# A change to a kernel

A Trainium2 kernel in raw Bass. Each change is traced through the code before it is run; then its result is given, and at the end why.

## The inputs

From the reference program:

~~~python
kernel_name = 'mk_adaln_d1_jaxref_r4_93bb07'
~~~

The reference program's inputs, by name, type and shape:

~~~text
L0_attn_x: float32 [4, 1024, 256]
L0_attn_Wq: float32 [256, 256]
L0_attn_Wk: float32 [256, 256]
L0_attn_Wv: float32 [256, 256]
L0_attn_Wo: float32 [256, 256]
L0_ffn_gate_w: float32 [16, 256]
L0_ffn_w_gate: float32 [16, 256, 128]
L0_ffn_w_up: float32 [16, 256, 128]
L0_ffn_w_down: float32 [16, 128, 256]
L0_ffn_ws_gate: float32 [256, 128]
L0_ffn_ws_up: float32 [256, 128]
L0_ffn_ws_down: float32 [128, 256]
L0_c: float32 [4, 256]
L0_wmod: float32 [256, 1536]
~~~

## The kernel

This version passes the check below. Parts that the changes do not touch are left out, as marked.

~~~python
from contextlib import ExitStack
import concourse.bass as bass
from concourse import mybir
ALU = mybir.AluOpType
ACT = mybir.ActivationFunctionType
AX = mybir.AxisListType
F32 = mybir.dt.float32
BF16 = mybir.dt.bfloat16
I32 = mybir.dt.int32
U32 = mybir.dt.uint32
ds = bass.ds
SP, PE = mybir.EngineType.SP, mybir.EngineType.PE
P = 128
MASKED = -1e30
# ... lines 15 to 21 stand in the diff
    NE, _, M = w_gate.shape
    H, SINKS, WINDOW = 16, 4, 128
    DH = D // H
    SCALE = DH ** -0.5
    TOPK, ROUTE_SCALE = 2, 2.5
    C = D // P
    CH = H // C
    HG = H // 4
    TPB = T // P
    TILES = B * TPB
    GROUP = 4
    GPB = TPB // GROUP
    CAP = B * T // P + 1
# ... lines 35 to 47 stand in the diff
        def sb(name, shape, dt=F32):
            return ctx.enter_context(nc.sbuf_tensor(name, shape, dt))
        def sem(name):
            return ctx.enter_context(nc.semaphore(name))
        slots = nc.dram_tensor("slots", (ROWS, DX), F32, kind="Internal").ap()
        ys = nc.dram_tensor("ys", (TOPK * B * T + NPAD * P, D), F32, kind="Internal").ap()
        mod_rows_out = nc.dram_tensor("mod_rows_out", (B, 4 * D), F32, kind="Internal").ap()
        bank = [ctx.enter_context(nc.psum_tensor(f"bank{i}", [P, 512], F32)) for i in range(8)]
        ident = sb("ident", [P, P])
        ident_b = sb("ident_b", [P, P], BF16)
        before_b = sb("before_b", [P, P], BF16)
        ones_b = sb("ones_b", [P, P], BF16)
# ... lines 60 to 65 left out
        expert_row = sb("expert_row", [P, NE])
# ... lines 67 to 71 left out
        h_flat = h_sb[:].rearrange("p j d -> p (j d)")
# ... lines 73 to 85 left out
        w_gu = sb("w_gu", [P, NE * C * 2 * M])
# ... lines 87 to 92 left out
        wmod_flat = wmod_sb[:].rearrange("p c n -> p (c n)")
        kt_bd = wmod_flat[:, 0:H * P].rearrange("p (c i n) -> p c i n", c=C, i=CH)
        mod_col = sb("mod_col", [P, 2 * C * B])
        GA, SB_, CB, GB = range(4)
# ... lines 97 to 104 left out
        xs = sb("xs", [P, TILES * D])
# ... lines 106 to 146 left out
        sg = sb("sg", [P, UNROLL, M])
        act_sb = sb("act_sb", [P, UNROLL, M])
        act_t = sb("act_t", [P, UNROLL, P])
        logit = sb("logit", [P, TPB, NE])
        top_v = sb("top_v", [P, TPB, 8])
        top_i = sb("top_i", [P, TPB, 8], U32)
        top_if = sb("top_if", [P, GROUP, TOPK])
# ... lines 154 to 160 stand in the diff
        slot_i = sb("slot_i", [P, TOPK, TPB], I32)
        val_all = sb("val_all", [P, TOPK, TILES])
        e_neg = sb("e_neg", [P, TOPK * TILES])
# ... lines 164 to 183 stand in the diff
        xt = p_flat[:, 0:UNROLL * DX].rearrange("p (k d) -> p k d", d=DX)
# ... lines 185 to 194 stand in the diff
        col_ready mod_out mod_in sm_gate_ps sm_gate_sb
        sm_veps sm_rs sm_xnr sm_chain sm_hr sm_proj sm_vps sm_kqr sm_vr sm_log sm_sub sm_exp sm_ptp sm_ptr
        sm_ops sm_or sm_otp sm_otr sm_out sm_done
        at_ch at_xn at_xnt at_h at_q at_k at_v at_qs at_ks at_vs at_log at_sub
        at_exp at_pt at_pts at_o at_on at_ot at_ots at_out at_x
# ... lines 200 to 216 stand in the diff
            return mod_bc[:, ds(b * (4 * D) + kind * D, n * D)]
        class Chain:
            def __init__(self, eng, s, i=0, per=0, at=0):
                self.eng, self.s, self.i, self.per, self.n = eng, s, i, per, at
            def done(self, ins, alone=False):
                ins.then_inc(self.s, 1)
                self.n += 1
                wait = wait_apart if alone else type(self.eng).wait_ge
                wait(self.eng, self.s, self.i * self.per + self.n)
        def wait_apart(eng, s, value):
            eng.wait_ge(s, value)
            if not isinstance(value, int):
                eng.sem_inc(S["waited_apart"], 1)
        def pad_rows(j):
            return pads[:, 2 * j:2 * j + DX]
        def pad_experts(eng, engine, first):
            rows = nc.values_load_multi_w_load_instructions(
                misc[0:1, first:first + NE // 2], (engine,), min_val=0, max_val=ROWS - P,
                skip_runtime_bounds_check_because="a count of at most all tokens, on its expert's first row")[1]
# ... lines 236 to 242 stand in the diff
            return nc.values_load_multi_w_load_instructions(
                tab[0:1, ds(first, n)], (engine,), min_val=0, max_val=top,
                skip_runtime_bounds_check_because="the experts' numbers and tiles are clamped where the table is made")[1]
        block = ctx.enter_context(nc.Block())
        @block.sync
        def _(sp):
# ... lines 249 to 259 left out
            for b in range(B):
                dst = xs[:, b * TPB * D:(b + 1) * TPB * D].rearrange("p (j d) -> p j d", d=D)
                sp.dma_start(dst, x[b].rearrange("(j p) d -> p j d", p=P)).then_inc(ld_x[b], 16)
                if b == 0:
                    sp.dma_start(w_route[:, :, NE:NE + M], chunks(ws_gate)).then_inc(S["ld_ws"], 16)
                    sp.dma_start(w_route[:, :, NE + M:NR], chunks(ws_up)).then_inc(S["ld_ws"], 16)
# ... lines 266 to 269 left out
            for b in range(B):
                sp.dma_start(mod_bc[:, b * 4 * D:(b + 1) * 4 * D],
                             mod_rows_out[b:b + 1, :].to_broadcast([P, 4 * D])).then_inc(S["mod_in"], 16)
            sp.wait_ge(S["sm_done"], 1)
            for b in range(B):
                sp.wait_ge(ld_x[b], 16)
# ... lines 276 to 278 left out
            gu = w_gu[:].rearrange("p (c e m) -> p e c m", c=C, m=2 * M)
            for n, w in enumerate((w_gate, w_up)):
                for c in range(C):
                    sp.dma_start(gu[:, :, c, n * M:(n + 1) * M],
# ... lines 283 to 285 left out
            sp.wait_ge(S["const"], N_CONST)
            for s in range(SPARE):
                r = (NE * CAP + s) * P
                sp.dma_start(slots[r:r + P, :], pad_rows(NE + s)).then_inc(S["pad_dmas"], 16)
            sp.wait_ge(S["tables"], 1)
            pad_experts(sp, SP, 0)
            sp.wait_ge(S["tables"], 2)
            last4, fours = tile_count(sp)
            sp.wait_ge(S["pad_dmas"], 16 * (SPARE + NE))
            for s in scattered:
# ... lines 296 to 301 stand in the diff
                    rows = table(SP, TABLE + t, UNROLL, ROWS - P)
                if n > 0:
# ... lines 304 to 309 stand in the diff
                for k in range(UNROLL):
                    wait_apart(sp, ex_tr_ps[k], n)
                    wait_apart(sp, row_ready[k], n)
                    load(rows[k], k)
# ... lines 314 to 342 stand in the diff
            c.done(pool.memset(ident[:], 0.0))
            c.done(pool.affine_select(out=ident[:], in_=ident[:], pattern=[[-1, P]], compare_op=ALU.not_equal,
                                        fill=1.0, base=0, channel_multiplier=1))
            c.done(pool.memset(minus_half[:], -0.5))
            c.done(pool.memset(head_block[:], 1.0))
            c.done(pool.affine_select(out=head_block[:], in_=head_block[:], pattern=[[-SINKS, H]],
                                      compare_op=ALU.is_ge, fill=0.0, base=0, channel_multiplier=1))
            c.done(pool.affine_select(out=head_block[:], in_=head_block[:], pattern=[[SINKS, H]],
                                      compare_op=ALU.is_ge, fill=0.0, base=SINKS - 1, channel_multiplier=-1))
            c.done(pool.memset(own_rows[:], 1.0))
            c.done(pool.affine_select(out=own_rows[:], in_=own_rows[:], pattern=[[-DH, CH]],
                                      compare_op=ALU.is_ge, fill=0.0, base=0, channel_multiplier=1))
            c.done(pool.affine_select(out=own_rows[:], in_=own_rows[:], pattern=[[DH, CH]],
                                      compare_op=ALU.is_ge, fill=0.0, base=DH - 1, channel_multiplier=-1))
            c.done(pool.tensor_copy(ident_b[:], ident[:]))
            c.done(pool.memset(small_mask_b[:], 0.0))
            c.done(pool.affine_select(out=small_mask_b[:], in_=small_mask_b[:],
                                      pattern=[[-SINKS, B], [0, H], [-1, SINKS]], compare_op=ALU.is_ge,
                                      fill=MASKED, base=0, channel_multiplier=1))
            c.done(pool.affine_select(out=small_mask_b[:], in_=small_mask_b[:],
                                      pattern=[[SINKS, B], [0, H], [0, SINKS]], compare_op=ALU.is_ge,
# ... lines 364 to 368 left out
            c.done(pool.affine_select(out=causal_b[:], in_=causal_b[:], pattern=[[-1, P]], compare_op=ALU.is_ge,
                                      fill=MASKED, base=0, channel_multiplier=1))
            c.done(pool.memset(pick_rows[:], 0.0))
            c.done(pool.affine_select(out=pick_rows[:], in_=pick_rows[:], pattern=[[-1, B], [0, SINKS]],
                                      compare_op=ALU.not_equal, fill=1.0, base=0, channel_multiplier=1))
            c.done(pool.memset(before_b[:], 0.0))
            c.done(pool.affine_select(out=before_b[:], in_=before_b[:], pattern=[[-1, P]], compare_op=ALU.is_ge,
                                      fill=1.0, base=0, channel_multiplier=1))
            c.done(pool.memset(ones_b[:], 1.0))
            c.done(pool.memset(v_aug[:], 1.0))
            c.done(pool.memset(counted_b[:], 0.0))
            c.done(pool.memset(pads[:, 0:D], 0.0))
            c.done(pool.memset(pads[:, D:], -1.0))
            c.done(pool.iota(token2[:], pattern=[[2 * P, TILES]], base=0, channel_multiplier=2,
                             allow_small_or_imprecise_dtypes=True))
            c.done(pool.iota(pads[:, D::2], pattern=[[P, NPAD]], base=TOPK * B * T - 1, channel_multiplier=1,
                             allow_small_or_imprecise_dtypes=True))
            c.done(pool.memset(ones_row[:], 1.0))
            c.done(pool.iota(expert_no[:], pattern=[[1, NE]], base=0, channel_multiplier=0,
# ... lines 388 to 397 stand in the diff
                pool.tensor_tensor(rstd[:, r], veps[:, r], minus_half[:, r], ALU.pow).then_inc(S["ln_rstd"], 1)
            def scatter(j):
                for k in range(TOPK):
# ... lines 401 to 411 left out
            for b in range(B):
                rsqrt(b, 1, NORMED[1])
                if b > 0:
                    pool.wait_ge(S["slots_ready"], b * GPB)
# ... lines 416 to 418 left out
                pool.tensor_tensor(wsd_gated[:], wsd_sb[:], mbc(b, GB), ALU.mult).then_inc(S["wsd_ready"], 1)
                if b > 0:
                    scatter(GROUP + 2)
                    scatter(GROUP + 3)
# ... lines 423 to 425 left out
                pool.wait_ge(S["slots_ready"], b * GPB + 1)
# ... lines 427 to 430 left out
            pool.wait_ge(S["slots_ready"], B * GPB)
            for j in range(GROUP, TPB):
                scatter(j)
            pool.wait_ge(S["tables"], 2)
            last4, fours = tile_count(pool)
# ... lines 436 to 453 stand in the diff
            act.dma_start(wmod_sb[:], w_mod.rearrange("(c p) n -> p c n", p=P)).then_inc(S["ld_wmod"], 16)
            for b in range(B):
                act.dma_start(sm_q[b * SINKS:(b + 1) * SINKS, :], x[b, T - P - SINKS:T - P, :])\
# ... lines 457 to 464 left out
            act.activation(sm_p[:], sm_p[:], ACT.Exp, scale=SCALE).then_inc(S["sm_exp"], 1)
# ... lines 466 to 469 left out
            act.wait_ge(S["const"], N_CONST)
# ... lines 471 to 480 left out
            def at_exp(b, g):
                act.wait_ge(S["at_sub"], b * (HG + 1) + g + 1)
                if g == HG:
                    act.activation(p_sink[:], p_sink[:], ACT.Exp, scale=SCALE).then_inc(S["at_exp"], 1)
# ... lines 485 to 497 left out
            def second_keys(b, heads):
                for i in heads:
                    last = act.activation(kt_bd[:, 1, i, :], bank[4][:, 2 * P:3 * P], ACT.Copy,
                                          scale=own_rows[:, i:i + 1])
# ... lines 502 to 553 left out
            act.wait_ge(S["tables"], 1)
            pad_experts(act, mybir.EngineType.Activation, NE // 2)
            act.activation(e_neg[:], val_all[:].rearrange("p k t -> p (k t)"), ACT.Exp, scale=-1.0)\
                .then_inc(S["e_ready"], 1)
            act.activation(silu_first[:], ones_row[0:1, 0:1], ACT.Silu)
            act.wait_ge(S["tables"], 2)
            last4, fours = tile_count(act)
            def ex_h(k, n):
                act.wait_ge(ex_tr_ps[k], n)
                copy(ht[:, k, :, :].rearrange("p c n -> p (c n)"), bank[k % 2][:, 0:D]).then_inc(ex_ht[k], 1)
            def ex_weights(k, e):
                copy(w_now[:, k % 2, :, :], w_gu[:].rearrange("p (c n) -> p c n", c=C)[:, :, ds(e, 2 * M)])\
                    .then_inc(ex_w[k], 1)
# ... lines 567 to 572 stand in the diff
            ex_weights(0, e[0])
            ex_h(0, 1)
            for t in range(SURE):
                k, n = t % UNROLL, t // UNROLL + 1
                if k == UNROLL - 1:
                    e = table(ACTE, t + 1, UNROLL, (NE - 1) * 2 * M)
# ... lines 579 to 584 stand in the diff
                for k in range(UNROLL - 1):
                    ex_weights(k + 1, e[k])
                    ex_h(k + 1, n)
                    ex_s(k, n)
# ... lines 589 to 602 stand in the diff
            def transpose(o, i):
                n = i.shape[0]
                return nc.tensor.transpose(o, i, ident[0:n, 0:n])
# ... lines 606 to 617 left out
            for s in range(2 * C):
                for k in range(C):
                    last = mm(bank[2][:, s * B:(s + 1) * B], wmod_sb[:, k, s * P:(s + 1) * P], cond_t[:, k, :],
# ... lines 621 to 653 left out
            pe.wait_ge(S["const"], N_CONST)
# ... lines 655 to 752 left out
            def gate_up(b, j, first=False):
# ... lines 754 to 757 left out
                for k in range(C):
                    last = mm(bank[1][:, 0:NR], ht[:, (j - 1) % UNROLL, k, :], w_route[:, k, :],
# ... lines 760 to 766 left out
            def down(b, j, first=False):
# ... lines 768 to 770 left out
                if not first or j >= 4:
                    pe.wait_ge(S["y_added"], b * TPB + j - 3)
                if j == 2 or j == GROUP + 2:
                    pe.wait_ge(S["rank_read"], b * GPB + j // GROUP)
                mm(bank[3][:, 0:D], act_t[:, (j - 3) % UNROLL, :], wsd_gated[:], start=True, stop=True)\
# ... lines 776 to 785 stand in the diff
                for i in range(GROUP - 1):
                    last = mm(bank[3][:, D + (i + 1) * NE:D + GROUP * NE], ones_b[:],
                              mask_b[:, i:i + 1, :].to_broadcast([P, GROUP - 1 - i, NE]), start=False,
                              stop=(i == GROUP - 2), skip_group_check=True)
# ... lines 790 to 850 left out
            down(B, 0)
            act_tr(B, 1)
# ... lines 853 to 860 stand in the diff
            def ex_tr(k, n):
                pe.wait_ge(xt_in[k], n * 16)
# ... lines 863 to 865 left out
            def ex_gu(k, n):
                pe.wait_ge(ex_ht[k], n)
                for half in range(2):
                    for c in range(C):
                        last = mm(bank[2 + k % 2][:, half * P:(half + 1) * P],
                                  w_now[:, k % 2, c, half * M:(half + 1) * M],
                                  ht[:, k, c, :], start=(c == 0), stop=(c == C - 1))
                last.then_inc(ex_gu_ps[k], 1)
            def ex_dn(k, e, n):
                pe.wait_ge(ex_act_sb[k], n)
                mm(bank[6 + k % 2][:, 0:D], act_t[:, k, :], w_dn[:, ds(e, D)], start=True, stop=True)\
                    .then_inc(ex_y_ps[k], 1)
            e = table(PE, 0, UNROLL, (NE - 1) * 2 * M)
            ex_tr(0, 1)
# ... lines 880 to 885 stand in the diff
                if k == 0 and t > 0:
                    e = table(PE, t, UNROLL, (NE - 1) * 2 * M)
            with pe.Fori(SURE // UNROLL, fours) as u:
                e = table(PE, u * UNROLL - 1, UNROLL + 1, (NE - 1) * 2 * M)
# ... lines 890 to 894 left out
            e = table(PE, last4 * UNROLL + UNROLL - 1, 1, (NE - 1) * 2 * M)
            ex_dn(UNROLL - 1, e[0], fours)
        @block.vector
        def _(dve):
# ... lines 899 to 901 left out
            def at_norm(b, at):
                at.done(v.bn_stats(at_stats[:], xcols(b * TPB + TPB - 1)), alone=True)
                at.done(v.bn_aggr(at_mv[:], at_stats[:]))
                v.tensor_scalar(at_rs[:, 0:1], at_mv[:, 1:2], EPS, None, ALU.add).then_inc(S["ln_veps"], 1)
            def at_xn(b):
                dve.wait_ge(S["ln_rstd"], norm_no(b, "a"))
                v.tensor_scalar(at_xn_sb[:], xcols(b * TPB + TPB - 1), at_mv[:, 0:1], at_rs[:, 1:2], ALU.subtract,
                                ALU.mult).then_inc(S["at_xn"], 1)
            def at_modulate(b):
                dve.wait_ge(S["at_xnt"], b + 1)
                for k in range(C):
                    v.tensor_scalar(at_ht[:, k, :], bank[7][:, k * P:(k + 1) * P],
                                    mod_col[:, ds(b + (C + k) * B, 1)], mod_col[:, ds(b + k * B, 1)],
                                    ALU.mult, ALU.add).then_inc(S["at_h"], 1)
            def at_keys(b):
                dve.wait_ge(S["at_k"], b + 1)
                v.tensor_tensor(kt_bd[:, 0, :, :], bank[5][:, 0:P].unsqueeze(1).to_broadcast([P, CH, P]),
                                own_rows[:].unsqueeze(2).to_broadcast([P, CH, P]), ALU.mult).then_inc(S["at_ks"], 1)
# ... lines 920 to 922 left out
            def at_less_max(b, g, at):
# ... lines 924 to 927 left out
                v.tensor_scalar(less_max[:, hs], m_all[:, hs], -SCALE, None, ALU.mult).then_inc(S["at_sub"], 1)
# ... lines 929 to 937 left out
            def at_add(b, at):
# ... lines 939 to 941 left out
                v.tensor_tensor(tail, tail, o_g[:], ALU.add).then_inc(S["at_x"], 1)
            def norm_stats(b, n, ln):
                r = range(TPB)[NORMED[n]]
                for j in r:
                    v.bn_stats(st[:, j, :], xcols(b * TPB + j)).then_inc(S["ln_ch"], 1)
# ... lines 947 to 954 left out
            def h_tile(b, j, first):
                dve.wait_ge(S["ln_rstd"], norm_no(b, 0 if j < 2 else 1 if j < TPB - 1 else 2))
                v.scalar_tensor_tensor(centred[:, j % 2, :], xcols(b * TPB + j), mv[:, j, 0:1], mbc(b, CB),
                                       ALU.subtract, ALU.mult).then_inc(S["h_cent"], 1)
                if not first:
                    dve.wait_ge(scattered[j // 2], b * (2 * 16 * TOPK))
                wait_apart(dve, S["h_cent"], b * TPB + j + 1)
                v.scalar_tensor_tensor(h_sb[:, j, 0:D], centred[:, j % 2, :], rstd[:, j:j + 1], mbc(b, SB_),
                                       ALU.mult, ALU.add).then_inc(S["h_ready"], 1)
            def activation(b, j):
                k = (j - 1) % TPB
                dve.wait_ge(S["tanh_ready"], b * TPB + j)
                v.scalar_tensor_tensor(act_sb[:, k % UNROLL, :], sg[:, k % UNROLL, :], 1.0, bank[1][:, NE + M:NR],
                                       ALU.add, ALU.mult).then_inc(S["act_ch"], 1)
                v.tensor_scalar(logit[:, k, :], bank[1][:, 0:NE], SATURATED, None, ALU.min)\
                    .then_inc(S["lg_ready"], 1)
                wait_apart(dve, S["act_ch"], b * TPB + j)
                v.scalar_tensor_tensor(act_sb[:, k % UNROLL, :], bank[1][:, NE:NE + M], 0.5,
                                       act_sb[:, k % UNROLL, :], ALU.mult, ALU.mult).then_inc(S["act_ready"], 1)
                wait_apart(dve, S["lg_ready"], b * TPB + j)
                v.max(top_v[:, k, :], logit[:, k, :]).then_inc(S["top_ch"], 1)
                wait_apart(dve, S["top_ch"], b * (2 * TPB) + 2 * j - 1)
                v.max_index(top_i[:, k, :], top_v[:, k, :], logit[:, k, :]).then_inc(S["top_ch"], 1)
            def add_y(b, j):
                dve.wait_ge(S["y_ps"], b * TPB + j - 2)
                x = xcols(b * TPB + j - 3)
                v.tensor_tensor(x, x, bank[3][:, 0:D], ALU.add).then_inc(S["y_added"], 1)
            def chosen(b, j):
                first = b * TPB + j - GROUP
                g = 1 if j == 0 else 0
                r = slice(g * GROUP, (g + 1) * GROUP)
                rt = Chain(dve, S["rt_ch"], b, GPB * RT_CH, -g * RT_CH)
                dve.wait_ge(S["top_ch"], b * (2 * TPB) + 2 * j)
                v.tensor_copy(val_all[:, :, ds(first, GROUP)], top_v[:, r, 0:TOPK].rearrange("p t k -> p k t"))\
                    .then_inc(S["rt_ch"], 1)
                rt.n += 1
                rt.done(v.tensor_copy(top_if[:], top_i[:, r, 0:TOPK]))
                for n in range(TOPK):
                    rt.done(v.tensor_tensor(hot[:, n, :, :], expert_no[:].unsqueeze(1).to_broadcast([P, GROUP, NE]),
                                            top_if[:, :, n:n + 1].to_broadcast([P, GROUP, NE]), ALU.is_equal))
                for col, src in ((D, token2[:, ds(first, GROUP)]), (D + 1, top_if[:, :, 0])):
                    v.tensor_copy(h_sb[:, r, col], src).then_inc(S["rt_ch"], 1)
                    rt.n += 1
                v.tensor_tensor(mask_b[:], hot[:, 0, :, :], hot[:, 1, :, :], ALU.add).then_inc(S["masks"], 1)
                dve.wait_ge(S["masks"], b * GPB + 1 - g)
                rt.done(v.tensor_reduce(mask_sum[:], mask_b[:].rearrange("p t e -> p e t"), AX.X, ALU.add))
# ... lines 1001 to 1008 stand in the diff
                wait_apart(dve, S["y_ps"], b * TPB + j - 2)
                v.tensor_tensor(place[:], bank[3][:, D:D + GROUP * NE].rearrange("p (t e) -> p t e", e=NE),
                                expert_row[:].unsqueeze(1).to_broadcast([P, GROUP, NE]), ALU.add)\
# ... lines 1012 to 1014 left out
            def placed(b, j, rt):
                g = 1 if j == 1 else 0
                dve.wait_ge(S["rank_read"], b * GPB + 1 - g)
                for n in range(TOPK):
                    rt.done(v.tensor_tensor(at_place[:, n, :, :], place[:], hot[:, n, :, :], ALU.mult))
                rt.done(v.tensor_reduce(slot_f[:], at_place[:], AX.X, ALU.add))
                r = slice(g * GROUP, (g + 1) * GROUP)
# ... lines 1022 to 1026 left out
            v.tensor_scalar(sm_rstd[:, 0:1], sm_mv[:, 1:2], EPS, None, ALU.add).then_inc(S["sm_veps"], 1)
# ... lines 1028 to 1036 left out
            for k in range(C):
                view = bank[0][:, k * 2 * NB:(k + 1) * 2 * NB].rearrange("p (n b i) -> p n b i", n=2, b=B)
                for b in range(B):
                    v.tensor_scalar(sm_h[:, k, :, b, :], view[:, :, b, :],
                                    mod_col[:, (C + k) * B + b:(C + k) * B + b + 1],
                                    mod_col[:, k * B + b:k * B + b + 1], ALU.mult, ALU.add).then_inc(S["sm_hr"], 1)
# ... lines 1043 to 1064 left out
            dve.wait_ge(S["const"], N_CONST)
# ... lines 1066 to 1073 left out
            dve.wait_ge(S["const"], N_CONST)
# ... lines 1075 to 1091 left out
            dve.wait_ge(ld_x[0], 16)
            at, ln = Chain(dve, S["at_ch"]), Chain(dve, S["ln_ch"])
# ... lines 1094 to 1105 left out
            v.tensor_tensor(sm_x1, sm_x1, sm_q, ALU.add).then_inc(S["sm_done"], 1)
            dve.wait_ge(S["mod_in"], 16 * B)
            dve.wait_ge(S["ld_ws"], 48)
            for b in range(B):
# ... lines 1110 to 1115 left out
                if not first:
                    rt = chosen(b, 0)
# ... lines 1118 to 1144 left out
                if b + 1 < B:
                    dve.wait_ge(ld_x[b + 1], 16)
                    at_norm(b + 1, at)
                    norm_stats(b + 1, 0, ln)
                rt = chosen(b, 4)
# ... lines 1150 to 1160 left out
                placed(b, 5, rt)
# ... lines 1162 to 1173 left out
            rt = chosen(B, 0)
            ranked(B, 1, rt)
            placed(B, 1, rt)
# ... lines 1177 to 1215 stand in the diff
                dve.wait_ge(ex_silu[k], n)
                v.tensor_tensor(act_t[:, k, :], bank[2 + k % 2][:, P:2 * P], sg[:, k, :], ALU.mult)\
                    .then_inc(ex_act_sb[k], 1)
            def ex_y(k, n, stored):
                dve.wait_ge(ex_y_ps[k], n)
                if stored is not None:
                    dve.wait_ge(y_out[k], stored * 16)
                v.tensor_copy(y_sb[:, k, :], bank[6 + k % 2][:, 0:D]).then_inc(ex_y_sb[k], 1)
            def rows(t, col, k, n):
# ... lines 1225 to 1236 stand in the diff
                    wait_apart(dve, y_out[k], u * 16)
                    rows(u * UNROLL + k, SURE + k, k, n)
                    ex_y((k - 2) % UNROLL, n if k >= 2 else u, u if k >= 2 else u - 1)
# ... lines 1240 to 1254 stand in the diff
        "L0_ffn_w_up", "L0_ffn_w_down", "L0_ffn_ws_gate", "L0_ffn_ws_up", "L0_ffn_ws_down", "L0_c", "L0_wmod"]
_OUTS = [((4, 1024, 256), "float32")]
def kernel(**inputs):
# ... lines 1258 to 1272 left out
    got = tuple(r.results[0][f"out_{i}_dram"] for i in range(len(_OUTS)))
    return got[0]
~~~

## The check

Each version is built for the chip and then run in the instruction-level simulator with its race detector on. The run must end, and the outputs must be finite and agree with the reference within bounds. A version can fail by a data race, a semaphore race, a deadlock, NaN or inf, wrong values, a read of memory that it has not written, or a refusal by the build. The simulator fills memory that was never written with NaN and refuses most reads of bytes that still belong to an earlier tile. The race detector takes semaphore waits and drains, with what follows from them, as order. Queue order serves between TensorE's matmuls and transposes, except in the row-tile case below; on another engine it does not order a compute instruction's write after an earlier compute instruction's read, whatever the distance. It also counts as data races, when nothing orders them, two engines on one PSUM bank and 32-partition quadrant, reads included; two matmuls from different row tiles of one tiling mode into one bank and quadrant; and two Pool instructions in which different Q7 cores both read or both write the same 16 partitions, the cores being counted from each operand's start partition. A wait on an engine's compute instruction covers its earlier compute instructions. Most reads of SBUF or PSUM bytes last written under another tensor's name are refused, padding included.

## Change 1, to the kernel above

~~~diff
--- before.py
+++ after.py
@@ -15,7 +15,6 @@
 EPS = 1e-5
 SATURATED = 16.6355
 UNROLL = 4
-SPARE = 2 * UNROLL
 def bass_adaln_attention_moe(nc, x, wq, wk, wv, wo, gate_w, w_gate, w_up, w_down, ws_gate, ws_up,
                              ws_down, cond, w_mod, out):
     B, T, D = x.shape
@@ -35,13 +34,18 @@
     MAX_TILES = (B * T * TOPK - NE) // P + NE
     MAX_TILES += -MAX_TILES % UNROLL
     MIN_TILES = B * T * TOPK // P
+    SURE = MIN_TILES + UNROLL
+    SPARE = SURE + 2 * UNROLL - MIN_TILES
     TABLE = MAX_TILES + UNROLL
     ROWS = (NE * CAP + SPARE) * P
     NB = B * SINKS
     DA = DH + 1
     DX = D + 2
     NPAD = NE + SPARE
-    SURE = MIN_TILES - UNROLL
+    HALVES = B * GPB
+    SEG = HALVES * NE
+    PER_HALF = GROUP * P * TOPK // P
+    ROUND = 2.0 ** 23
     NR = NE + 2 * M
     assert WINDOW == P and D == 2 * P and M == P and H * SINKS == 64
     with ExitStack() as ctx:
@@ -154,7 +158,7 @@
         hot = sb("hot", [P, TOPK, GROUP, NE])
         mask_b = sb("mask_b", [P, GROUP, NE], BF16)
         mask_sum = sb("mask_sum", [P, NE])
-        counted_b = sb("counted_b", [P, 2, NE], BF16)
+        counted_b = sb("counted_b", [P, HALVES + 1, NE], BF16)
         place = sb("place", [P, GROUP, NE])
         at_place = sb("at_place", [P, TOPK, GROUP, NE])
         slot_f = sb("slot_f", [P, TOPK, GROUP])
@@ -164,20 +168,22 @@
         score = sb("score", [P, TOPK, TILES])
         total = sb("total", [P, TILES])
         w_tok = sb("w_tok", [P, TOPK * TILES])
-        steps_no = sb("steps_no", [P, TABLE])
-        row_no = sb("row_no", [P, CAP - 1])
-        n_e = sb("n_e", [P, NE])
-        over = sb("over", [P, NE, CAP - 1])
-        nt_e = sb("nt_e", [P, NE])
-        ones_row = sb("ones_row", [P, NE])
-        end_e = sb("end_e", [P, NE])
+        tile_no = sb("tile_no", [P, 1])
+        ones_row = sb("ones_row", [P, SEG])
+        seg_step = sb("seg_step", [P, SEG])
         tile_e = sb("tile_e", [P, TABLE])
-        jump = sb("jump", [1, NE])
-        past = wmod_flat[:, 0:TABLE * NE].rearrange("p (t e) -> p t e", e=NE)
-        past_jump = wmod_flat[0:1, TABLE * NE:2 * TABLE * NE].rearrange("p (t e) -> p t e", e=NE)
-        past_rows = sb("past_rows", [1, TABLE])
-        n_over = sb("n_over", [1, MAX_TILES // UNROLL])
-        n_fours = sb("n_fours", [1, 1])
+        table_mem = [wmod_flat[:, n * 2 * P:n * 2 * P + 2 * P] for n in range(6)]
+        seg_c = table_mem[0][:, 0:SEG]
+        seg_k = table_mem[1][:, 0:NE + SEG]
+        seg_n = table_mem[2][:, 0:SEG]
+        seg_end = table_mem[3][:, 0:SEG]
+        seg_at = table_mem[4][:, 0:SEG + 1]
+        seg_sel = table_mem[5].rearrange("p (n s) -> p n s", n=2)
+        seg_jump = table_mem[0][:, SEG:2 * SEG]
+        seg_sum = sb("seg_sum", [P, 2])
+        seg_val = sb("seg_val", [P, 2])
+        seg_diag = sb("seg_diag", [P, 2, P], BF16)
+        n_fours = sb("n_fours", [1, 2])
         silu_first = sb("silu_first", [1, 1])
         tab = sb("tab", [1, 2 * TABLE], I32)
         misc = sb("misc", [1, NE + 1], I32)
@@ -185,10 +191,22 @@
         pt_flat = pt_win[:].rearrange("p h n -> p (h n)")
         y_sb = pt_flat[:, 0:UNROLL * D].rearrange("p (k d) -> p k d", d=D)
         row_i = sb("row_i", [P, SURE + UNROLL], I32)
-        QUAD = 4
-        RING = NE * C * 2 * M // (QUAD * TOPK * D)
-        LAST_QUAD = TILES - QUAD
-        got = w_gu[:].rearrange("p (t n d) -> p t n d", n=TOPK, d=D)
+        PAIR = 2
+        PAIRS = TILES // PAIR
+        AHEAD = 2 * (HALVES - 2)
+        got_mem = [h_flat[:, n * 1024:(n + 1) * 1024] for n in range(2)]
+        got_mem += [wmod_flat[:, n * 1024:(n + 1) * 1024] for n in range(3)] + [pt_flat[:, 1024:2048]]
+        RING = len(got_mem)
+        got_mem = [got_mem[p % RING] for p in range(AHEAD)]
+        got_mem += [w_gu[:, n * 1024:(n + 1) * 1024] for n in range(PAIRS - AHEAD)]
+        got_pair = [m.rearrange("p (t n d) -> p t n d", t=PAIR, n=TOPK) for m in got_mem]
+        LAG = 2 * UNROLL
+        def half_loaded(h):
+            return (h + 1) * PER_HALF + NE
+        def weigh_at(t):
+            d, odd = divmod(t - half_loaded(0) - LAG - 2, 2)
+            return d if d >= 0 and not odd and d < TILES else None
+        HEAD = sum(weigh_at(t) is not None for t in range(SURE))
         names = """
         ld_cond ld_wmod ld_small ld_wqk ld_wv ld_ws ld_exp x_small pad_dmas
         const setup_t cond_ready mod_ps mod_rows mod_ready col_ps
@@ -200,17 +218,20 @@
         ln_ch ln_veps ln_rstd h_cent h_ready wsd_ready
         tr_ps tr_sb gu_ps tanh_ready act_ch act_ready aps_ready act_t_sb y_ps y_added lg_ready top_ch rt_ch masks rank_ps
         rank_read slots_ready
-        cnt_ps tb tables waited_apart e_ready part_ready both_ready gated_ready out_ready saved
+        cnt_ps seg_ready seg_ps tb tables waited_apart e_ready part_ready both_ready gated_ready out_ready saved
         """.split()
         S = {n: sem(n) for n in names}
         ld_x = [sem(f"ld_x{b}") for b in range(B)]
         (xt_in, ex_tr_ps, ex_ht, ex_gu_ps, ex_silu, ex_act_sb, ex_w, ex_y_ps, ex_y_sb, row_ready,
-         y_out, got_in) = [
+         y_out) = [
             [sem(f"{n}{k}") for k in range(UNROLL)] for n in """
             xt_in ex_tr_ps ex_ht ex_gu_ps ex_silu ex_act_sb ex_w ex_y_ps ex_y_sb row_ready
-            y_out got_in""".split()]
+            y_out""".split()]
         scattered = [sem(f"scattered{j}") for j in range(0, TPB, 2)]
-        got_last = ld_x
+        got_in = [sem(f"got_in{r}") for r in range(RING)]
+        got_last = ld_x[0:PAIR]
+        def got(d, n):
+            return got_pair[d // PAIR][:, d % PAIR, n, :]
         def xcols(t):
             return xs[:, ds(t * D, D)]
         def mbc(b, kind, n=1):
@@ -236,7 +257,7 @@
             for j, row in enumerate(rows):
                 eng.dma_start(slots[ds(row, P), :], pad_rows(first + j)).then_inc(S["pad_dmas"], 16)
         def tile_count(eng):
-            last4 = eng.value_load(misc[0:1, NE:NE + 1], min_val=MIN_TILES // UNROLL - 1,
+            last4 = eng.value_load(misc[0:1, NE:NE + 1], min_val=SURE // UNROLL,
                                    max_val=MAX_TILES // UNROLL - 1)
             return last4, eng.snap(last4 + 1)
         def table(engine, first, n, top):
@@ -296,6 +317,18 @@
                 sp.wait_ge(s, 2 * 16 * TOPK * B)
             def load(row, k):
                 sp.dma_start(xt[:, k, :], slots[ds(row, P), :]).then_inc(xt_in[k], 16)
+            def load_rows(p):
+                t = p * PAIR
+                sp.dma_start(got_pair[p], ys[t * TOPK * P:(t + PAIR) * TOPK * P, :]
+                             .rearrange("(t p n) d -> p t n d", t=PAIR, n=TOPK)).then_inc(got_in[p % RING], 16)
+            def save(t, n):
+                sp.wait_ge(S["out_ready"], t + n)
+                b, j = divmod(t, TPB)
+                sp.dma_start(out[b, j * P:(j + n) * P, :].rearrange("(t p) d -> p t d", p=P),
+                             xs[:, t * D:(t + n) * D].rearrange("p (t d) -> p t d", d=D)).then_inc(S["saved"], 16)
+            def half_done(h):
+                for k in range(UNROLL):
+                    sp.wait_ge(y_out[k], half_loaded(h) // UNROLL * 16)
             for t in range(SURE + UNROLL):
                 k, n = t % UNROLL, t // UNROLL
                 if k == 0:
@@ -304,6 +337,18 @@
                     sp.wait_ge(ex_tr_ps[k], n)
                     sp.wait_ge(row_ready[k], n)
                 load(rows[k], k)
+                h, at = divmod(t - half_loaded(0) - LAG, PER_HALF)
+                if 0 <= h < HALVES - 3 and at < 2:
+                    if at == 0:
+                        half_done(h)
+                    load_rows(2 * h + at)
+                h = h - 2
+                if h >= 0 and at == 0:
+                    save(h * GROUP, GROUP)
+            h = HALVES - 3
+            half_done(h)
+            load_rows(2 * h)
+            load_rows(2 * h + 1)
             with sp.Fori(SURE // UNROLL, fours) as u:
                 rows = table(SP, u * UNROLL + TABLE + UNROLL, UNROLL, ROWS - P)
                 n = sp.snap(u + 1)
@@ -314,29 +359,18 @@
             for k in range(UNROLL):
                 wait_apart(sp, y_out[k], fours * 16)
                 wait_apart(sp, xt_in[k], fours * 16 + 16)
-            def load_rows(t, n):
-                at = t % (RING * QUAD)
-                sp.dma_start(got[:, at:at + n, :, :],
-                             ys[t * TOPK * P:(t + n) * TOPK * P, :].rearrange("(t p n) d -> p t n d", t=n, n=TOPK))\
-                    .then_inc(got_in[t // QUAD % RING] if n == QUAD else got_last[t - LAST_QUAD], 16)
-            def save(t, n):
-                sp.wait_ge(S["out_ready"], t + n)
-                b, j = divmod(t, TPB)
-                sp.dma_start(out[b, j * P:(j + n) * P, :].rearrange("(t p) d -> p t d", p=P),
-                             xs[:, t * D:(t + n) * D].rearrange("p (t d) -> p t d", d=D)).then_inc(S["saved"], 16)
-            for q in range(RING):
-                load_rows(q * QUAD, QUAD)
-            for t in range(0, LAST_QUAD, QUAD):
-                save(t, QUAD)
-                ahead = t + RING * QUAD
-                if ahead < LAST_QUAD:
-                    load_rows(ahead, QUAD)
-                elif ahead == LAST_QUAD:
-                    for i in range(QUAD):
-                        load_rows(ahead + i, 1)
-            for t in range(LAST_QUAD, TILES):
+            for p in range(AHEAD, PAIRS - 1):
+                load_rows(p)
+            p = PAIRS - 1
+            for i in range(PAIR):
+                t = p * PAIR + i
+                sp.dma_start(got_pair[p][:, i], ys[t * TOPK * P:(t + 1) * TOPK * P, :]
+                             .rearrange("(p n) d -> p n d", n=TOPK)).then_inc(got_last[i], 16)
+            for t in range(HALVES // 2 * GROUP - GROUP, TILES - GROUP, GROUP):
+                save(t, GROUP)
+            for t in range(TILES - GROUP, TILES):
                 save(t, 1)
-            sp.wait_ge(S["saved"], 16 * (LAST_QUAD // QUAD + QUAD))
+            sp.wait_ge(S["saved"], 16 * (HALVES - 1 + GROUP))
         @block.gpsimd
         def _(pool):
             c = Chain(pool, S["const"])
@@ -388,10 +422,10 @@
                              allow_small_or_imprecise_dtypes=True))
             c.done(pool.iota(expert_row[:], pattern=[[CAP * P, NE]], base=0, channel_multiplier=0,
                              allow_small_or_imprecise_dtypes=True))
-            c.done(pool.iota(steps_no[:], pattern=[[1, TABLE]], base=0, channel_multiplier=0,
+            c.done(pool.iota(tile_no[:], pattern=[[0, 1]], base=0, channel_multiplier=1,
                              allow_small_or_imprecise_dtypes=True))
-            c.done(pool.iota(row_no[:], pattern=[[P, CAP - 1]], base=0, channel_multiplier=0,
-                             allow_small_or_imprecise_dtypes=True))
+            c.done(pool.memset(seg_step[:], 1.0))
+            c.done(pool.memset(seg_step[:, NE - 1:SEG - 1:NE], 1.0 - NE))
             assert c.n == N_CONST
             def rsqrt(b, n, r):
                 pool.wait_ge(S["ln_veps"], norm_no(b, n))
@@ -436,18 +470,22 @@
             def put(t, k):
                 pool.indirect_dma_start(out=ys, out_offset=bass.IndirectOffsetOnAxis(ap=row_i[:, t:t + 1], axis=0),
                                         in_=y_sb[:, k, :], in_offset=None).then_inc(y_out[k], 16)
+            def add_out(d):
+                pool.wait_ge(S["gated_ready"], d + 1)
+                pool.tensor_tensor(xcols(d), xcols(d), got(d, 0), ALU.add).then_inc(S["out_ready"], 1)
             for t in range(SURE):
                 pool.wait_ge(ex_y_sb[t % UNROLL], t // UNROLL + 1)
                 put(t, t % UNROLL)
+                d = weigh_at(t - 2)
+                if d is not None:
+                    add_out(d)
             with pool.Fori(SURE // UNROLL, fours) as u:
                 n = pool.snap(u + 1)
                 for k in range(UNROLL):
                     wait_apart(pool, ex_y_sb[k], n)
                     put(SURE + k, k)
-            for t in range(TILES):
-                pool.wait_ge(S["gated_ready"], t + 1)
-                pool.tensor_tensor(xcols(t), xcols(t), got[:, t % (RING * QUAD), 0, :], ALU.add)\
-                    .then_inc(S["out_ready"], 1)
+            for d in range(sum(weigh_at(t - 2) is not None for t in range(SURE)), TILES):
+                add_out(d)
         @block.scalar
         def _(act):
             copy = lambda o, i: act.activation(o, i, ACT.Copy)
@@ -567,6 +605,16 @@
             def ex_s(k, n):
                 act.wait_ge(ex_gu_ps[k], n)
                 act.activation(sg[:, k, :], bank[2 + k % 2][:, 0:P], ACT.Silu).then_inc(ex_silu[k], 1)
+            def weigh(d):
+                p, i = divmod(d, PAIR)
+                if p < PAIRS - 1:
+                    act.wait_ge(got_in[p % RING], 16 * (p // RING + 1))
+                else:
+                    act.wait_ge(got_last[i], 2 * 16)
+                if d >= 2:
+                    act.wait_ge(S["both_ready"], d - 1)
+                act.activation(bank[4 + d % 2][:, 0:D], got(d, 0), ACT.Copy, scale=w_tok[:, d:d + 1])\
+                    .then_inc(S["part_ready"], 1)
             act.wait_ge(S["ld_exp"], 16 * (2 * C + 1))
             ACTE = mybir.EngineType.Activation
             e = table(ACTE, 0, UNROLL, (NE - 1) * 2 * M)
@@ -579,6 +627,9 @@
                 ex_weights((k + 1) % UNROLL, e[(k + 1) % UNROLL])
                 ex_h((k + 1) % UNROLL, n if k < UNROLL - 1 else n + 1)
                 ex_s(k, n)
+                d = weigh_at(t)
+                if d is not None:
+                    weigh(d)
             with act.Fori(SURE // UNROLL, fours) as u:
                 e = table(ACTE, u * UNROLL + 1, UNROLL, (NE - 1) * 2 * M)
                 n = act.snap(u + 1)
@@ -589,14 +640,8 @@
                 ex_weights(0, e[UNROLL - 1])
                 ex_h(0, n + 1)
                 ex_s(UNROLL - 1, n)
-            for t in range(TILES):
-                q, k = t // QUAD, t % (RING * QUAD)
-                if t < LAST_QUAD:
-                    act.wait_ge(got_in[q % RING], 16 * (q // RING + 1))
-                else:
-                    act.wait_ge(got_last[t - LAST_QUAD], 2 * 16)
-                act.activation(got[:, k, 0, :], got[:, k, 0, :], ACT.Copy, scale=w_tok[:, t:t + 1])\
-                    .then_inc(S["part_ready"], 1)
+            for d in range(HEAD, TILES):
+                weigh(d)
         @block.tensor
         def _(pe):
             mm = nc.tensor.matmul
@@ -776,10 +821,11 @@
                     .then_inc(S["y_ps"], 1)
             def rank(b, j):
                 g = 1 if j == 1 else 0
-                pe.wait_ge(S["masks"], b * GPB + 1 - g)
+                half = b * GPB - g
+                pe.wait_ge(S["masks"], half + 1)
                 pe.wait_ge(S["y_added"], b * TPB + j - 3)
                 o = bank[3][:, D:D + GROUP * NE]
-                mm(o, ones_b[:], counted_b[:, g, :].unsqueeze(1).to_broadcast([P, GROUP, NE]), start=True,
+                mm(o, ones_b[:], counted_b[:, half, :].unsqueeze(1).to_broadcast([P, GROUP, NE]), start=True,
                    stop=False, skip_group_check=True)
                 last = mm(o, before_b[:], mask_b[:].rearrange("p t e -> p (t e)"), start=False, stop=False,
                           skip_group_check=True)
@@ -853,8 +899,12 @@
             rank(B, 1)
             down(B, 1)
             pe.wait_ge(S["rt_ch"], RT_CH * GPB * B - AFTER_COUNTED)
-            mm(bank[0][:, 0:NE], ones_b[:], counted_b[:, 0, :], start=True, stop=True).then_inc(S["cnt_ps"], 1)
+            mm(bank[0][:, 0:SEG], ones_b[:], counted_b[:, 1:, :].rearrange("p l e -> p (l e)"), start=True, stop=True)\
+                .then_inc(S["cnt_ps"], 1)
             down(B, 2)
+            pe.wait_ge(S["seg_ready"], 1)
+            mm(bank[4][:, 0:2 * P], ones_b[:], seg_diag[:].rearrange("p n t -> p (n t)"), start=True, stop=True)\
+                .then_inc(S["seg_ps"], 1)
             pe.wait_ge(S["tables"], 2)
             pe.wait_ge(S["ld_exp"], 16 * (2 * C + 1))
             last4, fours = tile_count(pe)
@@ -880,6 +930,8 @@
             for t in range(SURE):
                 k, n = t % UNROLL, t // UNROLL + 1
                 ex_tr((k + 1) % UNROLL, n if k < UNROLL - 1 else n + 1)
+                if t == 1:
+                    pe.wait_ge(S["y_added"], TILES)
                 ex_gu(k, n)
                 if t >= 1:
                     ex_dn((k - 1) % UNROLL, e[(k - 1) % UNROLL], n if k >= 1 else n - 1)
@@ -1001,8 +1053,9 @@
                 return rt
             def ranked(b, j, rt):
                 g = 1 if j == 1 else 0
+                half = b * GPB - g
                 def count():
-                    rt.done(v.tensor_tensor(counted_b[:, 1 - g, :], counted_b[:, g, :], mask_sum[:], ALU.add))
+                    rt.done(v.tensor_tensor(counted_b[:, half + 1, :], counted_b[:, half, :], mask_sum[:], ALU.add))
                 if b == B:
                     count()
                 dve.wait_ge(S["rank_ps"], b * GPB + 1 - g)
@@ -1177,39 +1230,57 @@
             dve.wait_ge(S["cnt_ps"], 1)
             dve.wait_ge(S["slots_ready"], B * GPB)
             tb = Chain(dve, S["tb"])
-            tb.done(v.tensor_copy(n_e[:], bank[0][:, 0:NE]))
-            v.tensor_tensor(misc[:, 0:NE], n_e[0:1, :], expert_row[0:1, :], ALU.add).then_inc(S["tables"], 1)
+            v.tensor_tensor(misc[:, 0:NE], bank[0][0:1, SEG - NE:SEG], expert_row[0:1, :], ALU.add)\
+                .then_inc(S["tables"], 1)
+            v.memset(seg_k[:, 0:NE], 0.0).then_inc(S["tb"], 1)
+            tb.n += 1
+            tb.done(v.tensor_scalar(seg_c, bank[0][:, 0:SEG], 1.0 / P, (P - 1) / (2.0 * P), ALU.mult, ALU.add))
+            tb.done(v.tensor_scalar(seg_c, seg_c, ROUND, None, ALU.add))
+            tb.done(v.tensor_scalar(seg_k[:, NE:], seg_c, -ROUND, None, ALU.add))
+            tb.done(v.tensor_tensor(seg_n, seg_k[:, NE:], seg_k[:, 0:SEG], ALU.subtract))
+            tb.done(v.tensor_tensor_scan(seg_end, ones_row[:], seg_n, 0.0, ALU.mult, ALU.add))
+            v.tensor_scalar(seg_at[:, SEG:], seg_end[:, SEG - 1:], -1.0, None, ALU.mult).then_inc(S["tb"], 1)
+            tb.n += 1
+            tb.done(v.tensor_tensor(seg_at[:, 0:SEG], seg_k[:, NE:], seg_end, ALU.subtract))
+            v.scalar_tensor_tensor(seg_sel[:, 0, :], seg_end, tile_no[:], seg_step[:], ALU.is_le, ALU.mult)\
+                .then_inc(S["tb"], 1)
+            tb.n += 1
+            tb.done(v.tensor_tensor(seg_jump, seg_at[:, 1:], seg_at[:, 0:SEG], ALU.subtract))
+            tb.done(v.scalar_tensor_tensor(seg_sel[:, 1, :], seg_end, tile_no[:], seg_jump, ALU.is_le, ALU.mult))
+            tb.done(v.tensor_reduce(seg_sum[:], seg_sel, AX.X, ALU.add))
+            v.tensor_copy(seg_val[:, 0:1], seg_sum[:, 0:1]).then_inc(S["tb"], 1)
+            tb.n += 1
+            tb.done(v.scalar_tensor_tensor(seg_val[:, 1:2], seg_sum[:, 1:2], tile_no[:], seg_at[:, 0:1], ALU.add,
+                                           ALU.add))
+            v.tensor_tensor(seg_diag[:], ident[:].unsqueeze(1).to_broadcast([P, 2, P]),
+                            seg_val[:].unsqueeze(2).to_broadcast([P, 2, P]), ALU.mult).then_inc(S["seg_ready"], 1)
+            tb.done(v.tensor_scalar(n_fours[:, 0:1], seg_end[0:1, SEG - 1:], 1.0 / UNROLL, -2.5 / UNROLL, ALU.mult,
+                                    ALU.add))
+            tb.done(v.tensor_scalar(n_fours[:, 1:2], n_fours[:, 0:1], ROUND, None, ALU.add))
+            tb.done(v.tensor_scalar(misc[:, NE:NE + 1], n_fours[:, 1:2], -ROUND, float(SURE // UNROLL), ALU.add,
+                                    ALU.max))
             add_y(B, 1)
-            tb.done(v.tensor_tensor(over[:], n_e[:].unsqueeze(2).to_broadcast([P, NE, CAP - 1]),
-                                    row_no[:].unsqueeze(1).to_broadcast([P, NE, CAP - 1]), ALU.is_gt))
-            tb.done(v.tensor_reduce(nt_e[:], over[:], AX.X, ALU.add))
-            tb.done(v.tensor_tensor_scan(end_e[:], ones_row[:], nt_e[:], 0.0, ALU.mult, ALU.add))
-            tb.done(v.tensor_scalar(jump[:], nt_e[0:1, :], -float(P), float(CAP * P), ALU.mult, ALU.add))
-            tb.done(v.tensor_tensor(past, steps_no[:].unsqueeze(2).to_broadcast([P, TABLE, NE]),
-                                    end_e[:].unsqueeze(1).to_broadcast([P, TABLE, NE]), ALU.is_ge))
-            tb.done(v.tensor_tensor(past_jump, past[0:1, :, :], jump[:].unsqueeze(1).to_broadcast([1, TABLE, NE]),
-                                    ALU.mult))
-            tb.done(v.tensor_reduce(past_rows[:], past_jump, AX.X, ALU.add))
-            tb.done(v.tensor_reduce(tile_e[:], past, AX.X, ALU.add))
-            tb.done(v.tensor_tensor(n_over[:], end_e[0:1, NE - 1:NE].to_broadcast([1, MAX_TILES // UNROLL]),
-                                    steps_no[0:1, 0:MAX_TILES:UNROLL], ALU.is_gt))
-            tb.done(v.tensor_scalar(tile_e[:], tile_e[:], float(NE - 1), None, ALU.min))
-            tb.done(v.tensor_reduce(n_fours[:], n_over[:], AX.X, ALU.add))
-            tb.done(v.tensor_scalar(tab[:, 0:TABLE], tile_e[0:1, :], float(2 * M), None, ALU.mult))
-            tb.done(v.scalar_tensor_tensor(tab[:, TABLE:2 * TABLE], steps_no[0:1, :], float(P), past_rows[:], ALU.mult,
-                                           ALU.add))
+            dve.wait_ge(S["seg_ps"], 1)
+            tb.done(v.tensor_copy(tile_e[:], bank[4][:, 0:TABLE]))
+            v.tensor_scalar(tab[:, 0:TABLE], bank[4][0:1, 0:TABLE], NE - 1.0, 2.0 * M, ALU.min, ALU.mult)\
+                .then_inc(S["tb"], 1)
+            tb.n += 1
+            tb.done(v.scalar_tensor_tensor(seg_n[0:1, 0:TABLE], tile_e[0:1, :], float(CAP),
+                                           bank[4][0:1, P:P + TABLE], ALU.mult, ALU.add))
+            v.tensor_scalar(tab[:, TABLE:2 * TABLE], seg_n[0:1, 0:TABLE], float(P), None, ALU.mult)\
+                .then_inc(S["tables"], 1)
             add_y(B, 2)
-            v.tensor_scalar(misc[:, NE:NE + 1], n_fours[:], -1.0, None, ALU.add).then_inc(S["tables"], 1)
-            dve.wait_ge(S["e_ready"], 1)
-            sc = score[:].rearrange("p k t -> p (k t)")
-            tb.done(v.tensor_scalar(e_neg[:], e_neg[:], 1.0, None, ALU.add))
-            tb.done(v.reciprocal(sc, e_neg[:]))
-            tb.done(v.tensor_tensor(total[:], score[:, 0, :], score[:, 1, :], ALU.add))
-            tb.done(v.tensor_scalar(total[:], total[:], 1e-20, None, ALU.add))
-            tb.done(v.reciprocal(total[:], total[:]))
-            for n in range(TOPK):
-                tb.done(v.scalar_tensor_tensor(w_tok[:, n * TILES:(n + 1) * TILES], score[:, n, :], ROUTE_SCALE,
-                                              total[:], ALU.mult, ALU.mult))
+            def token_weights():
+                dve.wait_ge(S["e_ready"], 1)
+                sc = score[:].rearrange("p k t -> p (k t)")
+                tb.done(v.tensor_scalar(e_neg[:], e_neg[:], 1.0, None, ALU.add))
+                tb.done(v.reciprocal(sc, e_neg[:]))
+                tb.done(v.tensor_tensor(total[:], score[:, 0, :], score[:, 1, :], ALU.add))
+                tb.done(v.tensor_scalar(total[:], total[:], 1e-20, None, ALU.add))
+                tb.done(v.reciprocal(total[:], total[:]))
+                for n in range(TOPK):
+                    tb.done(v.scalar_tensor_tensor(w_tok[:, n * TILES:(n + 1) * TILES], score[:, n, :], ROUTE_SCALE,
+                                                  total[:], ALU.mult, ALU.mult))
             dve.wait_ge(S["tables"], 2)
             last4, fours = tile_count(dve)
             def ex_act(k, n):
@@ -1225,12 +1296,26 @@
                 dve.wait_ge(xt_in[k], n * 16)
                 v.scalar_tensor_tensor(row_i[:, col:col + 1], xt[:, k, D + 1:DX], tile_e[:, ds(t, 1)],
                                        xt[:, k, D:D + 1], ALU.not_equal, ALU.add).then_inc(row_ready[k], 1)
+            def both(d):
+                dve.wait_ge(S["part_ready"], d + 1)
+                v.scalar_tensor_tensor(bank[4 + d % 2][:, D:2 * D], got(d, 1), w_tok[:, d + TILES:d + TILES + 1],
+                                       bank[4 + d % 2][:, 0:D], ALU.mult, ALU.add).then_inc(S["both_ready"], 1)
+            def gated(d):
+                dve.wait_ge(S["both_ready"], d + 1)
+                v.tensor_tensor(got(d, 0), bank[4 + d % 2][:, D:2 * D], mbc(d // TPB, GB), ALU.mult)\
+                    .then_inc(S["gated_ready"], 1)
             for t in range(SURE):
                 k, n = t % UNROLL, t // UNROLL + 1
                 rows(t, t, k, n)
                 if t >= 2:
                     ex_y((t - 2) % UNROLL, (t - 2) // UNROLL + 1, (t - 2) // UNROLL if t - 2 >= UNROLL else None)
                 ex_act(k, n)
+                if weigh_at(t) is not None:
+                    both(weigh_at(t))
+                if weigh_at(t - 1) is not None:
+                    gated(weigh_at(t - 1))
+                if t == UNROLL:
+                    token_weights()
             with dve.Fori(SURE // UNROLL, fours) as u:
                 n = dve.snap(u + 1)
                 for k in range(UNROLL):
@@ -1240,15 +1325,10 @@
                     ex_act(k, n)
             ex_y(UNROLL - 2, fours, last4)
             ex_y(UNROLL - 1, fours, last4)
-            for t in range(TILES):
-                k = t % (RING * QUAD)
-                dve.wait_ge(S["part_ready"], t + 1)
-                v.scalar_tensor_tensor(got[:, k, 1, :], got[:, k, 1, :], w_tok[:, t + TILES:t + TILES + 1],
-                                       got[:, k, 0, :], ALU.mult, ALU.add).then_inc(S["both_ready"], 1)
-                dve.wait_ge(S["both_ready"], t + 1)
-                v.tensor_tensor(got[:, k, 0, :], got[:, k, 1, :], mbc(t // TPB, GB), ALU.mult)\
-                    .then_inc(S["gated_ready"], 1)
-N_CONST = 31
+            for d in range(HEAD, TILES):
+                both(d)
+                gated(d)
+N_CONST = 32
 RT_CH = 11
 AFTER_COUNTED = 3
 _INS = ["L0_attn_x", "L0_attn_Wq", "L0_attn_Wk", "L0_attn_Wv", "L0_attn_Wo", "L0_ffn_gate_w", "L0_ffn_w_gate",
~~~

### Trace

1. Hunks in order.
 - Constants: `SPARE`, `SURE`, `HALVES`, `SEG`, `PER_HALF`, `ROUND`.
 - `counted_b` grows to `HALVES + 1` rows.
 - Table buffers become slices of `wmod_flat`, plus `seg_*` tensors.
 - `got` becomes pairs over `h_flat`, `wmod_flat`, `pt_flat` and `w_gu`.
 - Semaphores `seg_ready`, `seg_ps` and six `got_in` are added.
 - SP interleaves `load_rows` and `save`; Pool gets new constants and `add_out`; ACT gets `weigh` into `bank[4 + d % 2]`.
 - PE: `counted_b[:, half]`, a matmul over `SEG` columns in bank 0, `seg_diag` into bank 4, a wait on `y_added`.
 - DVE: segment tables, `token_weights`, `both` and `gated` through banks 4 and 5.
 - `N_CONST` goes from 31 to 32.

2. Numbers. B=4, T=1024, D=256 and P=128 give TILES=32, CAP=33, HALVES=8. `seg_sel` views 256 columns as two rows of 128 and is written from `seg_end` of `SEG` columns, which fits NE=16, SEG=128. Then MIN_TILES=64, MAX_TILES=80, SURE=68, SPARE=12, TABLE=84, PAIRS=16, AHEAD=12, RING=6. `seg_k` needs 144 columns and `seg_at` 129, both under 256. `seg_jump` occupies 128:256 of `table_mem[0]`, next to `seg_c`.

3. Constants. Two iotas are removed; one iota and two memsets are added, net +1, matching 32.

4. Counting. `rank` uses half = b*2 - g, so the last is 7, and `masks` is awaited at half+1, the same value as before. The count writes row half+1, once each. The chain per half is 2 + 2 + 2 + 1 + 1 + 3 = 11, so 88 - 3 = 85 still covers the last count before the bank 0 matmul.

5. Is the ceiling exact? x/128 + 127/256 gives 0.496 at x=0, 0.504 at 1 and 1.496 at 128, and never exactly .5. Adding and subtracting 2^23 in separate instructions rounds it. `seg_at` = k - end, so tile + at is the index within the expert. Past the end, `tile_e` is 16 and the index is tile - total. All values in `seg_diag` stay far below 256, exact in BF16.

6. Tile count. For total 64, round(15.375)=15, raised to 17, so fours=18. The Fori runs once and tiles up to 75 are loaded; spare index 75-64=11 is below 12. For total 79, 19.125 gives 19, the maximum, and tile 83 is the last in `TABLE`. Bounds hold.

7. Does `tables` 2 now come too early? It precedes `add_y(B, 2)`, which reads bank 3. `ex_gu` for t=0 writes bank 2; t=1 writes bank 3 after `pe.wait_ge(S["y_added"], TILES)`. That line closes it. Bank 4 is read by DVE for `tile_e` and `tab` before the second increment, and ACT waits on `tables` 2 before any `weigh`. The earlier attention users of bank 4 are partly in left-out lines.

8. Loads of `ys`. `half_loaded(0)`=24, so `half_done(0)` waits for 96 on each `y_out`. `ex_y` waits for the previous store before the next copy, so increments of two puts do not mix. Later tiles hold only later halves' tokens. Ring reuse: pairs 6 and 7 load at t=56 and 57, after `save(0, 4)` at t=48 waited for `out_ready` 4. Pairs 8 and 9 load at t=64, after `save(4, 4)`. Pairs 10 and 11 load after `save(8, 4)`. Pair 12 onward uses `w_gu` after all stores. The saved count is 3+4=7=HALVES-1, plus 4 single ones. No cycle appears: `save(8, 4)` needs d=11, weighed at t=56, and its tiles are already loaded.

9. `weigh_at(t)` is (t-34)/2 for even t: d=0 at t=34, d=16 at t=66, HEAD=17. `token_weights` at t=4 is far ahead, carried to ACT through `ex_act` and `ex_gu`.

10. PSUM banks 4 and 5. ACT's `weigh(d)` writes `bank[4 + d % 2][:, 0:D]`. DVE's `both(d)` reads that and writes D:2D. `gated(d)` then reads D:2D of the same bank. Before `weigh(d)` the only wait on DVE is `act.wait_ge(S["both_ready"], d - 1)`, which is met when `both(d-2)` ends. Does anything hold `weigh(d)` until `gated(d-2)` is over?

11. Inside the SURE loop, take d=0: `both(0)` at t=34, `gated(0)` at t=35, `weigh(2)` at t=38. Before it ACT runs `ex_s`, which waits for `ex_gu` of tile 38. PE issued that after `ex_dn` of tile 36, which waited on `ex_act` of tile 36, and DVE runs that one after `gated(0)`. The order holds through the expert pipeline.

12. In the tail that pipeline is gone. ACT runs `for d in range(HEAD, TILES): weigh(d)`; DVE runs `both(d)` then `gated(d)`.
 - d=17 and d=18: `gated(15)` and `gated(16)` were issued in the SURE loop at t=65 and 67, and the Fori's expert waits order them.
 - d=19: `weigh(19)` waits for `both_ready` 18, given by `both(17)`. `gated(17)` waits for the same value 18. Both then start: ACT writes bank 5 columns 0:256 while DVE reads bank 5 columns 256:512, all 128 partitions.
 - `got_in` for pair 9 came at SP's t=64, and no `gated_ready` or `out_ready` reaches ACT there. The waits on later pairs concern only loads.
 The columns differ, but the Trainium skill's PSUM page says that two engines on one bank and quadrant collide whichever columns they touch. The pattern repeats up to d=31.

13. Remaining places. `both(d)` overwriting columns read by `gated(d-2)` on DVE is covered, since `gated(d-1)` waits on `both(d-1)`, which covers earlier DVE work. `scalar_tensor_tensor` in `both` has one PSUM input. `gated` writes `got(d, 0)` after ACT's read through `part_ready` and `both_ready`. Pool's add waits on `gated_ready`.

14. Tables, counts, bounds and loads hold on the printed lines. The one fault is the missing order between `weigh(d)` and `gated(d-2)` in the tail, where two engines are released by the same semaphore value onto one bank. The forecast is a data race reported as a PSUM bank conflict on bank 5, first at d=19.

Verdict before the run: it fails with a data race (chance of passing: 10 in 100).

### Result

The version failed with a data race.

~~~text
PsumBankConflict: PSUM bank conflict (core 0): Activation WRITE(bank5) and the earlier DVE READ(bank5) both use PSUM bank 5, partitions 0-31, and nothing orders them: the earlier instruction is DVE instruction #867 and engine Activation is only synchronized with DVE instructions through #866.
Prior Instruction I-7006 : DVE TensorTensor wait:S[both_ready]>=18 out=[dt.float32@wmod_sb_set+512:[[3072, 128], [1, 256]]] in=[dt.float32@bank5_set+256:[[512, 128], [1, 256]], dt.float32@mod_bc_set+2816:[[4096, 128], [1, 256]]] op=AluOpType.mult  update:S[gated_ready]++1
Current Instruction I-3057 : ACT Activation wait:S[both_ready]>=18 out=[dt.float32@bank5_set:[[512, 128], [1, 256]]] in=[dt.float32@wmod_sb_set+1536:[[3072, 128], [1, 256]], 0, dt.float32@w_tok_set+19:[[64, 128], [1, 1]], 0] func=ActivationFunctionType.Copy  update:S[part_ready]++1
~~~

## Trying a fix

Step 12 found this: the Activation is `weigh(19)`, writing bank 5 columns 0:256; DVE instruction #867 is `gated(17)`, reading columns 256:512. Both wait for `both_ready` 18, so ACT knows DVE only through #866. The missing wait is for `gated(d - 2)`, counted by `gated_ready` d - 1.

~~~diff
--- before.py
+++ after.py
@@ -613,5 +613,5 @@
                     act.wait_ge(got_last[i], 2 * 16)
                 if d >= 2:
-                    act.wait_ge(S["both_ready"], d - 1)
+                    act.wait_ge(S["gated_ready"], d - 1)
                 act.activation(bank[4 + d % 2][:, 0:D], got(d, 0), ACT.Copy, scale=w_tok[:, d:d + 1])\
                     .then_inc(S["part_ready"], 1)
~~~

`gated_ready` d - 1 is given by `gated(d - 2)`, which itself waits for `both(d - 2)`, so both uses of the bank end first. No cycle appears: in the SURE loop that `gated` is issued at DVE's t = 31 + 2d against ACT's 34 + 2d, and the tail alternates. Only DVE increments the semaphore, and each increment follows the one before. A later hidden fault in the last pairs remains possible. Chance of passing: 88 in 100.

The patched version passed the check.

The run confirms the cure in the simulator; the patched version was not run on a chip. The patch replaces one wait and adds no order beyond the missing one: in the head of the loop the expert pipeline already gave it. It gives up the overlap of `weigh(d)` with `gated(d - 2)` in the tail, and no other part of the change. The forecast's hidden fault in the last pairs did not show.

## Why change 1 failed

The rule is that of the stated check and of the Trainium skill's PSUM page: order between engines is owed per bank and quadrant, not per address. Before the change these sums used `got` in SBUF, where no bank was shared. A chip would be harmed where the two accesses overlap: that page reports a collision error and mostly wrong data for the reader, while a write that collides only with a read landed intact.

The trace in hindsight. Step 12 decided it, and the message confirms its pair.

False words: step 8, "Pairs 8 and 9 load at t=64". With `at` = (t - 32) mod 8, pair 8 loads at t=64 and pair 9 at t=65. Step 12 repeats it: "`got_in` for pair 9 came at SP's t=64" should be 65. Step 12 also says that no `out_ready` reaches ACT there, but pair 9 loads after `save(8, 4)`, so its `got_in` carries `out_ready` 12, and with it `gated(11)`. None of these slips touches the finding, since both loads are issued before the tail and carry no order from `gated(17)`. Step 1 lists six `got_in` as added, but the diff replaces four with six.

Recounted and right: SURE 68, SPARE 12, HEAD 17, the 85 of step 4, and seven grouped saves plus four single ones. The older attention use of bank 4 in step 7 rests partly on left-out lines; the patched version, which still writes banks 4 and 5 in `weigh`, was accepted by the simulator.

To carry over. When two engines pass data through halves of one PSUM bank, check each engine's wait against the other engine's last access, read or write, to that bank in the same 32-partition quadrants, whatever the columns, and repeat the check in the tail loop, where the pipeline that ordered them has ended.
